# A change to a kernel

A Trainium2 kernel in Tile for eight cores. Each change is traced through the code before it is run; then its result is given, and at the end why.

## The inputs

From the reference program:

~~~python
kernel_name = 'mk_seq_postln_d1_jaxref_r4_b59cee'
_drawn_inputs = setup_float32
def setup_float32(seed: int=0):
    np.random.seed(seed)
    _w = jnp.asarray
    def _L0_attn_setup():
        import jax, jax.numpy as jnp
        import numpy as np
        IN_FEATURES = 512
        HEAD_NUM = 64
        D = IN_FEATURES // HEAD_NUM
        SCALE = float(np.sqrt(D))
        key = jax.random.key(0)
        ks = jax.random.split(key, 9)
        F = IN_FEATURES
        x = jax.random.normal(ks[0], (4, 256, F), dtype=jnp.float32)
        w = lambda k: jax.random.normal(k, (F, F), dtype=jnp.float32) * 0.02
        b = lambda k: jax.random.normal(k, (F,), dtype=jnp.float32) * 0.01
        return {'x': x, 'Wq': w(ks[1]), 'bq': b(ks[2]), 'Wk': w(ks[3]), 'bk': b(ks[4]), 'Wv': w(ks[5]), 'bv': b(ks[6]), 'Wo': w(ks[7]), 'bo': b(ks[8])}
    _L0_attn_in = _L0_attn_setup()
    def _L0_ffn_setup():
        import jax, jax.numpy as jnp
        import numpy as np
        TOPK = 6
        CAP = 256
        ROUTE_SCALE = 1.0
        key = jax.random.key(0)
        k = jax.random.split(key, 6)
        B, T, C = (2, 512, 512)
        E, H, HS = (64, 64, 128)
        std = 0.01
        return {'x': jax.random.normal(k[0], (B, T, C), jnp.float32), 'w_gate': jax.random.normal(k[1], (C, E), jnp.float32) * std, 'w_shared_up': jax.random.normal(k[2], (C, 2 * HS), jnp.float32) * std, 'w_shared_down': jax.random.normal(k[3], (HS, C), jnp.float32) * std, 'w_up': jax.random.normal(k[4], (E, C, 2 * H), jnp.float32) * std, 'w_down': jax.random.normal(k[5], (E, H, C), jnp.float32) * std}
    _L0_ffn_in = _L0_ffn_setup()
    _d = {'L0_attn_x': _L0_attn_in['x'], 'L0_attn_Wq': _L0_attn_in['Wq'], 'L0_attn_bq': _L0_attn_in['bq'], 'L0_attn_Wk': _L0_attn_in['Wk'], 'L0_attn_bk': _L0_attn_in['bk'], 'L0_attn_Wv': _L0_attn_in['Wv'], 'L0_attn_bv': _L0_attn_in['bv'], 'L0_attn_Wo': _L0_attn_in['Wo'], 'L0_attn_bo': _L0_attn_in['bo'], 'L0_ffn_w_gate': _L0_ffn_in['w_gate'], 'L0_ffn_w_shared_up': _L0_ffn_in['w_shared_up'], 'L0_ffn_w_shared_down': _L0_ffn_in['w_shared_down'], 'L0_ffn_w_up': _L0_ffn_in['w_up'], 'L0_ffn_w_down': _L0_ffn_in['w_down']}
    _x0 = _d['L0_attn_x']
    _d['L0_attn_x'] = jax.random.normal(jax.random.fold_in(jax.random.key(0), 1), (1, 2048, 512), dtype=_x0.dtype)
    del _x0
    return _d
def setup_float32(seed=0):
    import zlib
    import numpy as np
    out = dict(_drawn_inputs(seed))
    spreads = {}
    factors = {'L0_attn_Wq': 8.0,
     'L0_attn_bq': 8.0,
     'L0_attn_Wk': 8.0,
     'L0_attn_bk': 8.0,
     'L0_attn_Wv': 7.693,
     'L0_attn_bv': 8.0,
     'L0_attn_Wo': 6.288,
     'L0_attn_bo': 5.907,
     'L0_ffn_w_gate': 8.0,
     'L0_ffn_w_shared_up': 8.0,
     'L0_ffn_w_shared_down': 8.0,
     'L0_ffn_w_up': 8.0,
     'L0_ffn_w_down': 8.0}
    for name, (base, spread) in spreads.items():
        noise = np.random.default_rng([zlib.crc32(name.encode()), seed]).standard_normal(out[name].shape)
        drawn = base * np.exp(spread * noise) if base else spread * noise
        out[name] = jnp.asarray(drawn.astype(out[name].dtype))
    for name, factor in factors.items():
        out[name] = (out[name] * factor).astype(out[name].dtype)
    return out
def setup_inputs():
    return {k: jnp.asarray(v).astype(jnp.bfloat16) for k, v in setup_float32(0).items()}
~~~

## The kernel

This version passes the check below. Parts that the changes do not touch are left out, as marked.

~~~python
import heapq
import numpy as np
import concourse.bass as bass
import concourse.tile as tile
from concourse import mybir
D = mybir.dt
ACT = mybir.ActivationFunctionType
ALU = mybir.AluOpType
AX = mybir.AxisListType
GROUPS = [list(range(8))]
PSUM = bass.MemoryType.PSUM
def input_shard_spec():
    c8 = ("core_a", "core_b", "hbm")
    return {
        "L0_attn_Wq": (None, c8),
        "L0_attn_Wk": (None, c8),
        "L0_attn_Wv": (None, c8),
        "L0_attn_bq": (c8,),
        "L0_attn_bk": (c8,),
        "L0_attn_bv": (c8,),
    }
class Task:
    def __init__(self, eng, dur, fn, deps, prio, acq, rel, lat):
        self.eng, self.dur, self.fn, self.prio = eng, dur, fn, prio
        self.deps = [d for d in deps if d is not None]
        self.acq, self.rel, self.lat = acq, rel, lat
        self.end = None
class Plan:
    SAME = {"DVE": 0.13, "ACT": 0.13, "PE": 0.0}
    def __init__(self, res):
        self.tasks = []
        self.res = {k: [0.0] * v for k, v in res.items()}
    def add(self, eng, dur, fn, deps=(), prio=0, acq=None, rel=(), lat=0.0):
        t = Task(eng, dur, fn, deps, prio, acq, rel, lat)
        self.tasks.append(t)
        return t
    def order(self):
        pending = list(self.tasks)
        free = {}
        out = []
        while pending:
            cand = {}
            for t in pending:
                if any(d.end is None for d in t.deps):
                    continue
                r = max([d.end + d.lat + (self.SAME.get(t.eng, 0.0) if d.eng == t.eng else 0.2) for d in t.deps], default=0.0)
                if t.acq is not None:
                    pool = self.res[t.acq]
                    if not pool:
                        continue
                    r = max(r, min(pool))
                cand.setdefault(t.eng, []).append((max(r, 0.0 if t.eng[0] == "*" else free.get(t.eng, 0.0)), t))
            best = None
            for eng, lst in cand.items():
                s0 = min(s for s, _ in lst)
                s, t = min(((s, t) for s, t in lst if s <= s0 + (0.25 if t.prio < 25 else 1e-9)), key=lambda p: p[1].prio)
                if best is None or s < best[0]:
                    best = (s, t)
            assert best is not None, "no runnable step"
            s, t = best
            if t.acq is not None:
                self.res[t.acq].remove(min(self.res[t.acq]))
            t.start, t.end = s, s + t.dur
            free[t.eng] = t.end
            for r in t.rel:
                self.res[r].append(t.end + 0.15)
            pending.remove(t)
            out.append(t)
        return out
def kernel(tc, ins, outs):
    nc = tc.nc
    x = ins["L0_attn_x"][0]
    out = outs[0][0]
    SC = float(1.0 / np.sqrt(8.0))
    ET = mybir.EngineType
    sel_np = np.zeros((64, 128), np.float32)
    for r in range(8):
        sel_np[r * 8 : r * 8 + r, :] = 1.0
    sel_dram = nc.inline_tensor(sel_np, name="sel_table")
    slot_np = np.tile(np.arange(32, dtype=np.float32)[None, :] - 200.0, (128, 1))
    slot_dram = nc.inline_tensor(slot_np, name="slot_table")
    from contextlib import ExitStack
    with ExitStack() as es:
        cp = es.enter_context(tc.tile_pool(name="const", bufs=1))
        ptp = es.enter_context(tc.tile_pool(name="ptp", bufs=7))
        sm = es.enter_context(tc.tile_pool(name="small", bufs=2))
        wk = es.enter_context(tc.tile_pool(name="work", bufs=1))
        psA = es.enter_context(tc.tile_pool(name="psA", bufs=2, space=PSUM))
        psB = es.enter_context(tc.tile_pool(name="psB", bufs=3, space=PSUM))
        psC = es.enter_context(tc.tile_pool(name="psC", bufs=1, space=PSUM))
        es.enter_context(tc.manual_schedule(engines={ET.PE, ET.Activation, ET.DVE}))
        def bank(dt=D.float32, shape=(128, 512)):
            return psB.tile(list(shape), dt, tag="bank", name="bank")
        def big():
            return psA.tile([128, 1024], D.float32, tag="big", name="big")
        def accb():
            return psC.tile([128, 512], D.float32, tag="acc", name="acc")
        P = Plan({"bank": 3, "big": 2, "acc": 1, "pt": 7, "or": 4, "xg": 4})
        xsrc = x.rearrange("(t p) f -> p t f", p=128)
        xn = []
        for c in range(8):
            t = wk.tile([128, 2, 512], D.bfloat16, tag="xn", bufs=8, name=f"xn{c}")
# ... lines 103 to 105 left out
        wqk = cp.tile([128, 4, 128], D.bfloat16, name="wqk")
        wv = cp.tile([128, 4, 64], D.bfloat16, name="wv")
        nc.scalar.dma_start(out=wqk[:, :, 64:128], in_=ins["L0_attn_Wq"].rearrange("(p k) n -> p k n", k=4))
        nc.scalar.dma_start(out=wqk[:, :, 0:64], in_=ins["L0_attn_Wk"].rearrange("(p k) n -> p k n", k=4))
        bqk_b = cp.tile([128, 1], D.bfloat16, name="bqk_b")
# ... lines 111 to 113 left out
        bv_c = cp.tile([128, 64], D.bfloat16, name="bv_c")
        nc.scalar.dma_start(out=bv_c[:], in_=ins["L0_attn_bv"].rearrange("(o n) -> o n", o=1).to_broadcast([128, 64]))
        bo_c = cp.tile([128, 512], D.bfloat16, name="bo_c")
        nc.scalar.dma_start(out=bo_c[:], in_=ins["L0_attn_bo"].rearrange("(o n) -> o n", o=1).to_broadcast([128, 512]))
        identb = cp.tile([128, 128], D.bfloat16, name="identb")
        nc.gpsimd.memset(identb[:], 1.0)
# ... lines 120 to 123 left out
        wsrc = cp.tile([128, 512], D.bfloat16, name="wsrc")
        nc.vector.memset(wsrc[:], 0.0)
        Q2 = wk.tile([128, 2048], D.float16, tag="Q2", name="Q2")
        K2 = wk.tile([128, 2048], D.float16, tag="K2", name="K2")
        KB = wk.tile([128, 2, 512], D.float16, tag="KB", name="KB")
        vaug = wk.tile([128, 16, 65], D.float16, name="vaug")
        nc.vector.memset(vaug[:, :, 64:65], 1.0)
        identf = cp.tile([128, 128], D.float32, name="identf")
        nc.gpsimd.tensor_copy(identf[:], identb[:])
        onesb = cp.tile([128, 128], D.bfloat16, name="onesb")
        nc.gpsimd.memset(onesb[:], 1.0)
        ltri = cp.tile([128, 128], D.bfloat16, name="ltri")
# ... lines 136 to 140 left out
        eps = cp.tile([128, 1], D.float32, name="eps")
        nc.gpsimd.memset(eps[:], 1e-5)
        zz = cp.tile([128, 64], D.float32, name="zz")
        nc.gpsimd.memset(zz[:], 0.0)
        magic = cp.tile([128, 1], D.float32, name="magic")
        nc.gpsimd.memset(magic[:], 1.5)
        bqk = cp.tile([128, 1], D.float32, name="bqk")
        bqs = cp.tile([128, 1], D.float32, name="bqs")
        G = {}
        T = {}
        def step(key, eng, dur, fn, deps=(), **kw):
            T[key] = P.add(eng, dur, fn, [T[d] for d in deps], **kw)
            return T[key]
        def pec(cols):
            return cols * 0.00051
        for c in range(8):
            step(("x", c), f"*x{c}", 3.0 + 0.8 * c, lambda: None)
        def bias_fn():
            nc.vector.tensor_copy(bqk[:], bqk_b[:])
            nc.vector.tensor_scalar_mul(bqs[:], bqk[:], SC)
# ... lines 161 to 164 left out
        KLP, VMP, VMB = 26, 20, "bank"
        EVS = {(0,0),(0,1),(1,0),(1,1),(2,0),(2,1),(3,0),(3,1)}
        def EVD(c, half):
            return (c, half) in EVS
        def tr_fn(c, half):
            if half == 0:
                xT[c] = wk.tile([128, 4, 512], D.bfloat16, tag="xT", bufs=4, name=f"xT{c}")
            pt = psA.tile([128, 2048], D.bfloat16, tag="big", name="big")
            for j in range(2):
                for kt in range(4):
                    nc.tensor.transpose(
                        pt[:, (j * 4 + kt) * 128 : (j * 4 + kt) * 128 + 128],
                        xn[2 * c + half][:, j, :].rearrange("p (a k) -> p k a", k=4)[:, kt, :],
                        identb[:],
                    )
            G["tr", c, half] = pt
        def ev_fn(c, half):
            dst = xT[c][:, :, half * 256 : half * 256 + 256].rearrange("p k (j a) -> p j k a", j=2)
            src = G["tr", c, half][:, 0:1024].rearrange("p (j k a) -> p j k a", j=2, k=4)
            if EVD(c, half):
                nc.vector.tensor_copy(dst, src)
            else:
                nc.scalar.copy(dst, src)
        def qk_fn(c):
            pq = G["qk", c] = bank()
            for kt in range(4):
                nc.tensor.matmul(pq[:], lhsT=wqk[:, kt, :], rhs=xT[c][:, kt, :], start=(kt == 0), stop=(kt == 3))
        def v_fn(c):
            pv = G["v", c] = bank() if VMB == "bank" else big()
            for j in range(4):
                for kt in range(4):
                    nc.tensor.matmul(
                        pv[:, j * 64 : j * 64 + 64],
                        lhsT=xT[c][:, kt, j * 128 : j * 128 + 128],
                        rhs=wv[:, kt, :],
                        start=(j == 0 and kt == 0),
                        stop=(j == 3 and kt == 3),
                        skip_group_check=True,
                    )
        def cs(c):
            return slice(512 * c, 512 * c + 512)
        def kev_fn(c):
            nc.scalar.activation(K2[0:64, cs(c)], G["qk", c][0:64, :], ACT.Identity, bias=bqk[0:64, :])
        def kb_fn(c):
            nc.gpsimd.tensor_copy(KB[64:128, c // 2, :], K2[0:64, cs(c)])
        def klo_fn(c):
            nc.vector.scalar_tensor_tensor(
                out=K2[64:128, cs(c)], in0=G["qk", c][0:64, :], scalar=bqk[0:64, :], in1=K2[0:64, cs(c)],
                op0=ALU.add, op1=ALU.subtract,
            )
        def one_fn(c):
            nc.gpsimd.memset(K2[96:97, cs(c)], 1.0)
        def qev_fn(c):
            nc.scalar.activation(Q2[64:128, cs(c)], G["qk", c][64:128, :], ACT.Identity, scale=SC, bias=bqs[64:128, :])
        def qd_fn(c):
            if c == 0:
                nc.vector.tensor_scalar(
                    out=Q2[0:64, cs(c)], in0=G["qk", c][64:128, :], scalar1=SC, scalar2=bqs[64:128, :],
                    op0=ALU.mult, op1=ALU.add,
                )
            else:
                nc.gpsimd.tensor_copy(Q2[0:64, cs(c)], Q2[64:128, cs(c)])
        def vev_fn(c):
            nc.scalar.copy(
                vaug[:, 4 * c : 4 * c + 4, 0:64], G["v", c][:, 0:256].rearrange("p (j f) -> p j f", j=4)
            )
        for c in range(4):
            for half in range(2):
                deps = [("x", 2 * c + half)]
                step(("tr", c, half), "PE", pec(1024), lambda c=c, h=half: tr_fn(c, h), deps, prio=10 + c, acq="big")
                on_dve = EVD(c, half)
                step(
                    ("ev", c, half), "DVE" if on_dve else "ACT", 0.6 if on_dve else 0.9,
                    lambda c=c, h=half: ev_fn(c, h), [("tr", c, half)], prio=10 + c, rel=["big"],
                )
            ev = [("ev", c, 0), ("ev", c, 1)]
# ... lines 241 to 243 left out
            if c == 0:
                step(("qd", c), "DVE", 0.6, lambda c=c: qd_fn(c), [("qev", c)], prio=10 + c)
            else:
                step(("qd", c), "POOL", 0.55, lambda c=c: qd_fn(c), [("qev", c)], prio=20 + c)
            step(
                ("klo", c), "DVE", 0.6, lambda c=c: klo_fn(c), [("kev", c), ("qd", c)], prio=KLP + c, rel=["bank"]
            )
            step(("one", c), "POOL", 0.3, lambda c=c: one_fn(c), [("klo", c)], prio=24 + c)
            if c % 2 == 1:
                step(("kb", c), "POOL", 0.55, lambda c=c: kb_fn(c), [("kev", c)], prio=19 + c)
        for c in range(4):
            ev = [("ev", c, 0), ("ev", c, 1)]
            step(("vm", c), "PE", 0.6, lambda c=c: v_fn(c), ev + ["wl", ("qk", 3)], prio=VMP + c, acq=VMB)
            step(("vev", c), "ACT", 0.3, lambda c=c: vev_fn(c), [("vm", c)], prio=VMP + c, rel=[VMB])
        def lw_fn():
            wo_b = wk.tile([128, 4, 512], D.bfloat16, tag="xT", bufs=4, name="wo_b")
            nc.sync.dma_start(out=wo_b[:], in_=ins["L0_attn_Wo"].rearrange("(k p) n -> p k n", p=128))
            wg_b = cp.tile([128, 4, 64], D.bfloat16, name="wg_b")
            nc.sync.dma_start(out=wg_b[:], in_=ins["L0_ffn_w_gate"].rearrange("(p k) n -> p k n", k=4))
            sel = cp.tile([8, 128], D.float32, name="sel")
            nc.sync.dma_start(out=sel[:], in_=sel_dram[bass.ds(pid * 8, 8), :])
            slotf = cp.tile([128, 32], D.float32, name="slotf")
            nc.sync.dma_start(out=slotf[:], in_=slot_dram[:, :])
            slotb = cp.tile([128, 32], D.bfloat16, name="slotb")
            nc.gpsimd.tensor_copy(slotb[:], slotf[:])
            G.update(slotb=slotb)
            xo = [cp.tile([128, 512], D.bfloat16, name=f"xo{h}") for h in range(2)]
            for h in range(2):
                nc.sync.dma_start(out=xo[h][:], in_=x[bass.ds(pid * 128 + h * 1024, 128), :])
            wsu = cp.tile([128, 4, 256], D.bfloat16, name="wsu")
            nc.sync.dma_start(out=wsu[:], in_=ins["L0_ffn_w_shared_up"].rearrange("(p k) n -> p k n", k=4))
            wsd = cp.tile([128, 512], D.bfloat16, name="wsd")
            nc.sync.dma_start(out=wsd[:], in_=ins["L0_ffn_w_shared_down"][:, :])
            wu, wd = [], []
            for g in range(8):
                t = cp.tile([128, 8, 4, 128], D.bfloat16, name=f"wu{g}")
# ... lines 280 to 283 left out
            for g in range(4):
                t = cp.tile([128, 8, 512], D.bfloat16, name=f"wd{g}")
# ... lines 286 to 290 left out
            wo = [wk.tile([128, 2, 512], D.float32r, tag="wo", bufs=2, name=f"wo{i}") for i in range(2)]
            for i in range(2):
                nc.gpsimd.tensor_copy(wo[i][:], wo_b[:, 2 * i : 2 * i + 2, :])
            wg = cp.tile([128, 4, 64], D.float32, name="wg")
            nc.gpsimd.tensor_copy(wg[:], wg_b[:])
            selb = cp.tile([8, 128], D.bfloat16, name="selb")
            nc.gpsimd.tensor_copy(selb[:], sel[:])
            xob = [cp.tile([128, 512], D.float32, name=f"xob{h}") for h in range(2)]
# ... lines 299 to 302 left out
        feats = [wk.tile([128, 8, 64], D.float32, tag="or", bufs=4, name=f"feats{h}") for h in range(2)]
        fr = [wk.tile([128, 8, 64], D.float32, tag="or", bufs=4, name=f"fr{h}") for h in range(2)]
        mx = cp.tile([128, 16, 2], D.float32, name="mx")
        P1E = 0
        CH = [(0, 2), (2, 3), (5, 3), (8, 3), (11, 3), (14, 2)]
        def p1_mm(j, u):
            ps = G["p1", j, u] = big()
            nc.tensor.matmul(
                ps[:, 0:512], lhsT=Q2[0:64, j * 128 : j * 128 + 128], rhs=K2[0:64, 1024 * u : 1024 * u + 512],
                start=True, stop=True,
            )
            nc.tensor.matmul(
                ps[:, 512:1024], lhsT=Q2[64:128, j * 128 : j * 128 + 128], rhs=KB[64:128, u, :],
                start=True, stop=True,
            )
        def p1_red(j, u):
            nc.vector.tensor_reduce(out=mx[:, j, u : u + 1], in_=G["p1", j, u][:], axis=AX.X, op=ALU.max)
# ... lines 320 to 326 left out
        def mr_red(c):
            j0, n = CH[c]
            G["m4", c] = sm.tile([128, 4], D.bfloat16, tag="m4", name="m4")
            nc.vector.tensor_reduce(out=G["m4", c][:, 0:n], in_=mx[:, j0 : j0 + n, :], axis=AX.X, op=ALU.max)
        def mr_tr(c):
            pm = G["pm", c] = bank(D.bfloat16, (128, 1024))
            for j in range(CH[c][1]):
                nc.tensor.transpose(pm[0:1, j * 128 : j * 128 + 128], G["m4", c][:, j : j + 1], identb[:])
        def mr_ev(c):
            j0, n = CH[c]
            nc.scalar.mul(Q2[96:97, j0 * 128 : (j0 + n) * 128], G["pm", c][0:1, 0 : n * 128], -1.0)
        def s_fn(c, tt):
            j0, n = CH[c]
            ps = G["s", c, tt] = bank()
            nc.tensor.matmul(
                ps[:, 0 : n * 128], lhsT=K2[:, tt * 128 : tt * 128 + 128],
                rhs=Q2[:, j0 * 128 : (j0 + n) * 128], start=True, stop=True,
            )
        def e_fn(c, tt):
            n = CH[c][1]
            pt = G["pt", c, tt] = ptp.tile([128, 384], D.float16, tag="pt", name="pt")
            nc.scalar.activation(pt[:, 0 : n * 128], G["s", c, tt][:, 0 : n * 128], ACT.Exp)
# ... lines 349 to 361 left out
        def n_fn(c):
            j0, n = CH[c]
            accv = G["acc", c][:, 0 : n * 65].rearrange("p (j f) -> p j f", j=n)
            rc = sm.tile([128, 4, 1], D.float32, tag="rc", name="rc")
            nc.vector.reciprocal(rc[:, 0:n], accv[:, :, 64:65])
            nc.vector.tensor_tensor(
                out=feats[c // 3][:, j0 % 8 : j0 % 8 + n, :],
                in0=accv[:, :, 0:64],
                in1=rc[:, 0:n].to_broadcast([128, n, 64]),
                op=ALU.mult,
            )
        def nb_fn(c):
            j0, n = CH[c]
            f = feats[c // 3][:, j0 % 8 : j0 % 8 + n, :]
            nc.gpsimd.tensor_tensor(out=f, in0=f, in1=bv_c[:].unsqueeze(1).to_broadcast([128, n, 64]), op=ALU.add)
# ... lines 377 to 400 left out
        def a2a_fn(h):
            with tc.collective(replica_groups=GROUPS, shared_outs=[fr[h][:]], sems=1) as cc:
                (r,) = cc.sems
                inc = cc.remote_dma_broadcast_einops(fr[h][:], feats[h][:], remote_sem=r, rearrange="R p S f -> S p R f")
                cc.wait_inc(r, inc, acquire=[fr[h][:]])
        for h in range(2):
            step(("a2a", h), "*cc", 3.0 + (2.0 if h == 0 else 0.5), lambda h=h: a2a_fn(h), [("nb", 3 * h + i) for i in range(3)])
        x1 = [cp.tile([128, 512], D.float32, name=f"x1_{h}") for h in range(2)]
        x1T = [cp.tile([128, 4, 128], D.bfloat16, name=f"x1T{h}") for h in range(2)]
        def pbank(h):
            return big() if h == 0 else bank()
        def pa_tr(h):
            pf = G["pf", h] = pbank(h)
            fv = fr[h][:].rearrange("p r f -> p (r f)")
            for kt in range(4):
                nc.tensor.transpose(pf[:, kt * 128 : kt * 128 + 128], fv[:, kt * 128 : kt * 128 + 128], identf[:])
        def pa_ev(h):
            G["fT", h] = sm.tile([128, 4, 128], D.float32r, tag="fx", bufs=1, name="fT")
            nc.scalar.copy(G["fT", h][:], G["pf", h][:, 0:512].rearrange("p (k a) -> p k a", k=4))
        def pa_wo(h):
            pw = G["pw", h] = pbank(h)
            for kt in range(4):
                nc.tensor.matmul(pw[:, 0:512], lhsT=G["fT", h][:, kt, :], rhs=G["wo"][kt // 2][:, kt % 2, :], start=(kt == 0), stop=(kt == 3))
        def pa_add(h):
            G["y", h] = sm.tile([128, 512], D.float32, tag="y", bufs=1, name="y")
            nc.vector.tensor_tensor(out=G["y", h][:], in0=G["pw", h][:, 0:512], in1=G["xo"][h][:], op=ALU.add)
        def ln_stats(key, src):
            st = sm.tile([128, 6], D.float32, tag="lnst", name="st")
            nc.vector.bn_stats(out=st[:], in_=src())
            G["mv", key] = sm.tile([128, 2], D.float32, tag="lnmv", name="mv")
            nc.vector.bn_aggr(out=G["mv", key][:], in_=st[:])
        def ln_newton(key):
            rs = G["rs", key] = sm.tile([128, 1], D.float32, tag="lnrs", name="rs")
            ve = G["ve", key] = sm.tile([128, 1], D.float32, tag="lnve", name="ve")
            nc.vector.tensor_scalar_add(ve[:], G["mv", key][:, 1:2], 1e-5)
            ri = rs[:].bitcast(D.int32)
            nc.vector.tensor_scalar(out=ri, in0=ve[:].bitcast(D.int32), scalar1=1, scalar2=None, op0=ALU.logical_shift_right)
            nc.vector.tensor_scalar(out=ri, in0=ri, scalar1=-1.0, scalar2=float(0x5F3759DF), op0=ALU.mult, op1=ALU.add)
        def ln_newton2(key):
            rs, ve = G["rs", key], G["ve", key]
            w = sm.tile([128, 1], D.float32, tag="lnw", name="w")
            for _ in range(3):
                nc.gpsimd.tensor_tensor(out=w[:], in0=rs[:], in1=rs[:], op=ALU.mult)
                nc.gpsimd.tensor_tensor(out=w[:], in0=w[:], in1=ve[:], op=ALU.mult)
                nc.gpsimd.tensor_scalar(out=w[:], in0=w[:], scalar1=-0.5, scalar2=1.5, op0=ALU.mult, op1=ALU.add)
                nc.gpsimd.tensor_tensor(out=rs[:], in0=rs[:], in1=w[:], op=ALU.mult)
        def ln_sqrt(key):
            G["sd", key] = sm.tile([128, 1], D.float32, tag="lnsd", name="sd")
            nc.scalar.activation(G["sd", key][:], G["mv", key][:, 1:2], ACT.Sqrt, bias=eps[:])
        def ln_recip(key):
            G["rs", key] = sm.tile([128, 1], D.float32, tag="lnrs", name="rs")
            nc.vector.reciprocal(G["rs", key][:], G["sd", key][:])
        def ln_norm(key, dst, src):
            nc.vector.tensor_scalar(
                out=dst, in0=src, scalar1=G["mv", key][:, 0:1], scalar2=G["rs", key][:],
                op0=ALU.subtract, op1=ALU.mult,
            )
        def pb_tr(h):
            px = G["px", h] = pbank(h)
            for kt in range(4):
                nc.tensor.transpose(
                    px[:, kt * 128 : kt * 128 + 128],
                    x1[h][:].rearrange("p (a k) -> p k a", k=4)[:, kt, :],
                    identf[:],
                )
        def pb_ev1(h):
            nc.scalar.copy(x1T[h][:], G["px", h][:, 0:512].rearrange("p (k a) -> p k a", k=4))
        def pb_ev2(h):
            G["xf", h] = sm.tile([128, 4, 128], D.float32, tag="fx", bufs=1, name="xf")
            nc.vector.tensor_copy(G["xf", h][:], G["px", h][:, 0:512].rearrange("p (k a) -> p k a", k=4))
        def pg_mm(h):
            pg = G["pg", h] = pbank(h)
            for kt in range(4):
                nc.tensor.matmul(
                    pg[:, 0:64], lhsT=G["xf", h][:, kt, :], rhs=G["wg"][:, kt, :], start=(kt == 0), stop=(kt == 3)
                )
        msk = [cp.tile([128, 64], D.bfloat16, name=f"msk{h}") for h in range(2)]
        wgt = [cp.tile([128, 64], D.float32, name=f"wgt{h}") for h in range(2)]
        cnt = [cp.tile([1, 64], D.bfloat16, name=f"cnt{h}") for h in range(2)]
        cntr = [cp.tile([8, 64], D.bfloat16, name=f"cntr{h}") for h in range(2)]
        def g_tanh(h):
            G["gs", h] = sm.tile([128, 64], D.float32, tag="gs", name="gs")
            nc.scalar.activation(G["gs", h][:], G["pg", h][:, 0:64], ACT.Tanh, scale=0.5)
        def g_top(h):
            s = G["gs", h]
            nc.vector.tensor_scalar(out=s[:], in0=s[:], scalar1=0.5, scalar2=0.5, op0=ALU.mult, op1=ALU.add)
            t8 = sm.tile([128, 8], D.float32, tag="t8", name="t8")
            nc.vector.max(out=t8[:], in_=s[:])
            gt = sm.tile([128, 64], D.float32, tag="ggt", name="ggt")
            ngt = sm.tile([128, 1], D.float32, tag="gngt", name="gngt")
            nc.vector.tensor_scalar(out=gt[:], in0=s[:], scalar1=t8[:, 5:6], scalar2=None, op0=ALU.is_gt)
            eq = sm.tile([128, 64], D.float32, tag="geq", name="geq")
            nc.vector.tensor_scalar(out=eq[:], in0=s[:], scalar1=t8[:, 5:6], scalar2=None, op0=ALU.is_equal)
            nc.vector.tensor_reduce(out=ngt[:], in_=gt[:], axis=AX.X, op=ALU.add)
            pre = sm.tile([128, 64], D.float32, tag="gpre", name="gpre")
# ... lines 496 to 503 left out
        def g_wgt(h):
            s = G["gs", h]
            ws = sm.tile([128, 1], D.float32, tag="gws", name="gws")
            nc.vector.tensor_tensor(out=s[:], in0=s[:], in1=msk[h][:], op=ALU.mult)
            nc.vector.tensor_reduce(out=ws[:], in_=s[:], axis=AX.X, op=ALU.add)
            nc.vector.reciprocal(ws[:], ws[:])
            nc.vector.tensor_scalar_mul(wgt[h][:], s[:], ws[:])
        def c_mm(h):
            G["pc", h] = pbank(h)
            nc.tensor.matmul(G["pc", h][0:1, 0:64], lhsT=onesb[:, 0:1], rhs=msk[h][:], start=True, stop=True)
        def c_ev(h):
            nc.scalar.copy(cnt[h][:], G["pc", h][0:1, 0:64])
        def c_ag(h):
            with tc.collective(replica_groups=GROUPS, shared_outs=[cntr[h][:]], sems=1) as cc:
                (r,) = cc.sems
                inc = cc.remote_dma_broadcast_einops(cntr[h][:], cnt[h][:], remote_sem=r, repeat="R p e -> S (R p) e")
                cc.wait_inc(r, inc, acquire=[cntr[h][:]])
        def g2_mm(h):
            pp = G["pp", h] = pbank(h)
            nc.tensor.matmul(pp[:, 0:64], lhsT=ltri[:], rhs=msk[h][:], start=True, stop=False)
            if h == 1:
                nc.tensor.matmul(pp[:, 0:64], lhsT=onesb[0:8, :], rhs=cntr[0][:], start=False, stop=False)
            nc.tensor.matmul(pp[:, 0:64], lhsT=G["selb"][:], rhs=cntr[h][:], start=False, stop=True)
        def grouped(t):
            return t[:].rearrange("p (Q b i) -> p Q i b", Q=8, b=2)
        def natural(t):
            return t.rearrange("p (Q i b) -> p Q i b", Q=8, b=2)
        wf = [cp.tile([128, 64], D.float32, name=f"wf{h}") for h in range(2)]
        wfg = [cp.tile([128, 64], D.bfloat16, name=f"wfg{h}") for h in range(2)]
        def g2_wf(h):
            nc.vector.scalar_tensor_tensor(
                out=wf[h][:], in0=G["pp", h][:, 0:64], scalar=256.0, in1=wgt[h][:], op0=ALU.is_lt, op1=ALU.mult
            )
            nc.vector.tensor_copy(grouped(wfg[h]), natural(wf[h][:]))
        loc = [cp.tile([128, 64], D.float32, name=f"loc{h}") for h in range(2)]
        locg = [cp.tile([128, 64], D.bfloat16, name=f"locg{h}") for h in range(2)]
        flag = [cp.tile([1, 1], D.int32, name=f"flag{h}") for h in range(2)]
        def gl_mm(h):
            G["pl", h] = pbank(h)
            nc.tensor.matmul(G["pl", h][:, 0:64], lhsT=ltri[:], rhs=msk[h][:], start=True, stop=True)
        def gl_m(h):
            nc.vector.scalar_tensor_tensor(
                out=loc[h][:], in0=G["pl", h][:, 0:64], scalar=-200.0, in1=msk[h][:], op0=ALU.add, op1=ALU.mult
            )
            nc.vector.tensor_copy(grouped(locg[h]), natural(loc[h][:]))
        def flag_fn(h):
            fm = sm.tile([1, 1], D.float32, tag="fm", name="fm")
            nc.vector.tensor_reduce(out=fm[:], in_=cnt[h][:], axis=AX.X, op=ALU.max)
            nc.vector.tensor_copy(flag[h][:], fm[:])
        for h in range(2):
            p0 = 20 if h == 0 else 22
            PB = "big" if h == 0 else "bank"
            step(("pa_tr", h), "PE", 0.84, lambda h=h: pa_tr(h), [("a2a", h)] + [("p1r", 12, 1)] * (h == 0), prio=p0, acq=PB)
            step(("pa_ev", h), "ACT", 0.48, lambda h=h: pa_ev(h), [("pa_tr", h)], prio=p0, rel=[PB])
            step(("pa_wo", h), "PE", pec(2048), lambda h=h: pa_wo(h), [("pa_ev", h), "lw"], prio=p0, acq=PB)
            step(("pa_add", h), "DVE", 0.6, lambda h=h: pa_add(h), [("pa_wo", h)], prio=p0, rel=[PB])
            step(("l1s", h), "DVE", 0.75, lambda h=h: ln_stats(("a", h), lambda: G["y", h][:]), [("pa_add", h)], prio=p0)
            if h == 0:
                step(("l1q", h), "DVE", 0.5, lambda h=h: ln_newton(("a", h)), [("l1s", h)], prio=p0)
                step(("l1r", h), "POOL", 2.0, lambda h=h: ln_newton2(("a", h)), [("l1q", h)], prio=p0)
            else:
                step(("l1q", h), "ACT", 2.8, lambda h=h: ln_sqrt(("a", h)), [("l1s", h)], prio=p0)
                step(("l1r", h), "DVE", 0.2, lambda h=h: ln_recip(("a", h)), [("l1q", h)], prio=p0)
            step(("l1n", h), "DVE", 0.6, lambda h=h: ln_norm(("a", h), x1[h][:], G["y", h][:]), [("l1r", h)], prio=p0)
            step(("pb_tr", h), "PE", 0.84, lambda h=h: pb_tr(h), [("l1n", h)], prio=p0, acq=PB)
            step(("pb_e1", h), "ACT", 0.48, lambda h=h: pb_ev1(h), [("pb_tr", h)], prio=p0)
            step(("pb_e2", h), "DVE", 0.6, lambda h=h: pb_ev2(h), [("pb_e1", h)], prio=p0, rel=[PB])
            step(("pg", h), "PE", 0.5, lambda h=h: pg_mm(h), [("pb_e2", h), "lw"], prio=p0, acq=PB)
            step(("gtanh", h), "ACT", 0.15, lambda h=h: g_tanh(h), [("pg", h)], prio=p0, rel=[PB])
            step(("gtop", h), "DVE", 1.8, lambda h=h: g_top(h), [("gtanh", h)], prio=p0)
            step(("gwgt", h), "DVE", 0.8, lambda h=h: g_wgt(h), [("gtop", h)], prio=p0)
            step(("cmm", h), "PE", 0.05, lambda h=h: c_mm(h), [("gtop", h)], prio=p0, acq=PB)
            step(("cev", h), "ACT", 0.1, lambda h=h: c_ev(h), [("cmm", h)], prio=p0, rel=[PB])
            step(("cag", h), "*cc", 3.0, lambda h=h: c_ag(h), [("cev", h)])
            step(
                ("g2mm", h), "PE", 0.15, lambda h=h: g2_mm(h), [("cag", h), ("cag", 0)], prio=p0, acq=PB
            )
            step(("g2wf", h), "DVE", 0.2, lambda h=h: g2_wf(h), [("g2mm", h), ("gwgt", h)], prio=p0, rel=[PB])
            step(("glmm", h), "PE", 0.05, lambda h=h: gl_mm(h), [("gtop", h)], prio=p0, acq=PB)
            step(("glm", h), "DVE", 0.4, lambda h=h: gl_m(h), [("glmm", h)], prio=p0, rel=[PB])
            step(("flag", h), "DVE", 0.35, lambda h=h: flag_fn(h), [("cev", h)], prio=p0)
        Hs = [cp.tile([128, 128], D.bfloat16, name=f"Hs{h}") for h in range(2)]
        x1b = [cp.tile([128, 512], D.bfloat16, name=f"x1b{h}") for h in range(2)]
        hT = [cp.tile([128, 8, 128], D.bfloat16, name=f"hT{h}") for h in range(2)]
        oh, ohw, xg, oT = {}, {}, {}, {}
        def x1b_fn(h):
            nc.gpsimd.tensor_copy(x1b[h][:], x1[h][:])
        def oh_fn(h, q):
            if q % 2 == 0:
                oh[h, q // 2] = wk.tile([128, 32, 32], D.bfloat16, tag="xn", bufs=8, name=f"oh{h}{q}")
            nc.vector.tensor_tensor(
                out=oh[h, q // 2][:, 16 * (q % 2) : 16 * (q % 2) + 16, :],
                in0=locg[h][:, 16 * q : 16 * q + 16].unsqueeze(2).to_broadcast([128, 16, 32]),
                in1=G["slotb"][:].unsqueeze(1).to_broadcast([128, 16, 32]), op=ALU.is_equal,
            )
        def ohw_fn(h, k):
            ohw[h, k] = wk.tile([128, 32, 32], D.bfloat16, tag="xn", bufs=8, name=f"ohw{h}{k}")
            nc.gpsimd.tensor_tensor(
                out=ohw[h, k][:], in0=oh[h, k][:],
                in1=wfg[h][:, 32 * k : 32 * k + 32].unsqueeze(2).to_broadcast([128, 32, 32]), op=ALU.mult,
            )
        def ga_fn(h, q, k2):
            if k2 == 0:
                xg[h, q] = wk.tile([128, 4, 512], D.bfloat16, tag="xT", bufs=4, name=f"xg{h}{q}")
            ps = G["ga", h, q, k2] = big()
            for i in range(2):
                nc.tensor.matmul(
                    ps[:, 512 * i : 512 * i + 512],
                    lhsT=x1b[h][:].rearrange("p (a k) -> p k a", k=4)[:, 2 * k2 + i, :],
                    rhs=oh[h, q // 2][:, 16 * (q % 2) : 16 * (q % 2) + 16, :].rearrange("p e s -> p (e s)"),
                    start=True, stop=True,
                )
        def ge_fn(h, q, k2):
            dst = xg[h, q][:, 2 * k2 : 2 * k2 + 2, :].rearrange("p k s -> p (k s)")
            (nc.scalar.copy if k2 == 0 else nc.vector.tensor_copy)(dst, G["ga", h, q, k2][:])
        def um_fn(h, q):
            ps = G["u", h, q] = bank()
            for g in range(4):
                Q, b = 2 * q + g // 2, g % 2
                for kt in range(4):
                    for i in range(4):
                        e = 8 * Q + 2 * i + b
                        o = (4 * g + i) * 32
                        nc.tensor.matmul(
                            ps[32 * i : 32 * i + 32, 128 * g : 128 * g + 128], lhsT=xg[h, q][:, kt, o : o + 32],
                            rhs=G["wu"][e // 8][:, e % 8, kt, :],
                            start=(g == 0 and kt == 0), stop=(g == 3 and kt == 3), skip_group_check=True,
                        )
        def ua_fn(h, q):
            sg = G["sg", h, q] = sm.tile([128, 4, 64], D.bfloat16, tag="sg", bufs=3, name="sg")
            nc.scalar.activation(sg[:], G["u", h, q][:].rearrange("p (g n) -> p g n", g=4)[:, :, 0:64], ACT.Silu)
        def ux_fn(h, q):
            hq = G["hq", h, q] = sm.tile([128, 4, 64], D.bfloat16, tag="hq", bufs=2, name="hq")
            nc.vector.tensor_tensor(
                out=hq[:], in0=G["u", h, q][:].rearrange("p (g n) -> p g n", g=4)[:, :, 64:128], in1=G["sg", h, q][:],
                op=ALU.mult,
            )
        def ht_fn(h, q):
            pt = G["ht", h, q] = bank(D.bfloat16, (128, 1024))
            for k in range(2):
                nc.tensor.transpose(
                    pt[:, 128 * k : 128 * k + 128],
                    G["hq", h, q][:, 2 * k : 2 * k + 2, :].rearrange("p g n -> p (g n)"), identb[:],
                )
        def he_fn(h, q):
            nc.vector.tensor_copy(
                hT[h][:, 2 * q : 2 * q + 2, :].rearrange("p k s -> p (k s)"), G["ht", h, q][:, 0:256]
            )
        def dm_fn(h, Q):
            ps = G["d", h, Q] = big()
            for b in range(2):
                for i in range(4):
                    nc.tensor.matmul(
                        ps[32 * i : 32 * i + 32, 512 * b : 512 * b + 512],
                        lhsT=hT[h][64 * b : 64 * b + 64, Q, 32 * i : 32 * i + 32],
                        rhs=G["wd"][Q // 2][64 * b : 64 * b + 64, 4 * (Q % 2) + i, :],
                        start=True, stop=True, skip_group_check=True,
                    )
        def de_fn(h, Q):
            o = G["or", h, Q] = wk.tile([128, 1024], D.bfloat16, tag="or", bufs=4, name="orr")
            (nc.scalar.copy if DEA(Q) else nc.vector.tensor_copy)(o[:], G["d", h, Q][:])
        def DEA(Q):
            return Q % 4 != 3
        def ot_fn(h, k):
            pt = G["ot", h, k] = bank(D.bfloat16, (128, 1024))
            w = ohw[h, k][:].rearrange("p e s -> p (e s)")
            for g in range(8):
                nc.tensor.transpose(pt[:, 128 * g : 128 * g + 128], w[:, 128 * g : 128 * g + 128], identb[:])
        def oe_fn(h, k):
            if k == 0:
                oT[h] = wk.tile([128, 16, 128], D.bfloat16, tag=("Q2", "K2")[h], name=f"oT{h}")
            nc.vector.tensor_copy(
                oT[h][:, 8 * k : 8 * k + 8, :].rearrange("p g t -> p (g t)"), G["ot", h, k][:]
            )
        def cm_fn(h, Q):
            if Q == 0:
                G["po", h] = accb()
                nc.tensor.matmul(G["po", h][:], lhsT=Hs[h][:], rhs=G["wsd"][:], start=True, stop=False)
            for b in range(2):
                nc.tensor.matmul(
                    G["po", h][:], lhsT=oT[h][:, 2 * Q + b, :], rhs=G["or", h, Q][:, 512 * b : 512 * b + 512],
                    start=False, stop=(Q == 7 and b == 1),
                )
        def us_mm(h):
            ps = G["us", h] = bank()
            for which in range(2):
                for kt in range(4):
                    nc.tensor.matmul(
                        ps[:, which * 128 : which * 128 + 128], lhsT=G["wsu"][:, kt, which * 128 : which * 128 + 128],
                        rhs=x1T[h][:, kt, :],
                        start=(which == 0 and kt == 0), stop=(which == 1 and kt == 3), skip_group_check=True,
                    )
        def us_act(h):
            sg = G["sgs", h] = sm.tile([128, 4, 64], D.bfloat16, tag="sg", bufs=3, name="sg")
            nc.scalar.activation(sg[:, 0:2, :].rearrange("p a b -> p (a b)"), G["us", h][:, 128:256], ACT.Silu)
        def us_mul(h):
            nc.vector.tensor_tensor(
                out=Hs[h][:], in0=G["us", h][:, 0:128], in1=G["sgs", h][:, 0:2, :].rearrange("p a b -> p (a b)"),
                op=ALU.mult,
            )
        ovw = cp.tile([128, 64], D.float32, name="ovw")
        ovs = cp.tile([128, 128], D.bfloat16, name="ovs")
        ovh = cp.tile([128, 128], D.bfloat16, name="ovh")
        def over_fn(h):
            rv = nc.values_load(
                flag[h][:], engines={ET.PE, ET.Activation, ET.DVE}, min_val=0, max_val=128,
                skip_runtime_bounds_check_because="a count of 128 tokens' selections of one expert",
            )
            with tc.If(rv > 32):
                nc.vector.scalar_tensor_tensor(
                    out=ovw[:], in0=loc[h][:], scalar=-168.0, in1=wf[h][:], op0=ALU.is_ge, op1=ALU.mult
                )
                nc.vector.tensor_tensor(out=ovw[:], in0=ovw[:], in1=msk[h][:], op=ALU.mult)
                ps = accb()
                for e in range(64):
                    b = e % 2
                    for kt in range(4):
                        nc.tensor.matmul(
                            ps[:, 0:128], lhsT=G["wu"][e // 8][:, e % 8, kt, :], rhs=x1T[h][:, kt, :],
                            start=(kt == 0), stop=(kt == 3),
                        )
                    nc.scalar.activation(ovs[64:128, :], ps[0:64, 0:128], ACT.Silu)
                    nc.vector.tensor_tensor(
                        out=ovh[64 * b : 64 * b + 64, :], in0=ps[64:128, 0:128], in1=ovs[64:128, :], op=ALU.mult
                    )
                    nc.tensor.matmul(
                        ps[:], lhsT=ovh[64 * b : 64 * b + 64, :],
                        rhs=G["wd"][e // 16][64 * b : 64 * b + 64, (e % 16) // 2, :], start=True, stop=True,
                    )
                    nc.vector.scalar_tensor_tensor(
                        out=x1[h][:], in0=ps[:], scalar=ovw[:, e : e + 1], in1=x1[h][:], op0=ALU.mult, op1=ALU.add
                    )
        def l2_add(h):
            G["y2", h] = sm.tile([128, 512], D.float32, tag="y", bufs=1, name="y")
            nc.vector.tensor_tensor(out=G["y2", h][:], in0=G["po", h][:], in1=x1[h][:], op=ALU.add)
        def l2_norm(h, q):
            og = G["og", h, q] = cp.tile([128, 256], D.bfloat16, name=f"og{h}{q}")
            ln_norm(("b", h), og[:], G["y2", h][:, 256 * q : 256 * q + 256])
        def fin(h, q):
            tag = "wo" if h == 0 else ("Q2", "K2")[q]
            o = wk.tile([128, 8, 256], D.bfloat16, tag=tag, bufs=2 if h == 0 else 1, name=f"oall{h}{q}")
            with tc.collective(replica_groups=GROUPS, shared_outs=[o[:]], sems=1) as cc:
                (r,) = cc.sems
                inc = cc.remote_dma_broadcast_einops(o[:], G["og", h, q][:], remote_sem=r, repeat="R p f -> S p R f")
                cc.wait_inc(r, inc, acquire=[o[:]])
            dst = out[h * 1024 : (h + 1) * 1024, 256 * q : 256 * q + 256].rearrange("(r p) f -> p r f", p=128)
            for i in range(2):
                nc.sync.dma_start(out=dst[:, 4 * i : 4 * i + 4], in_=o[:, 4 * i : 4 * i + 4])
        last_e = ("e", 5, 15)
        for h in range(2):
            p0 = 200 + 100 * h
            step(("x1b", h), "POOL", 0.65, lambda h=h: x1b_fn(h), [("l1n", h)], prio=20)
            step(("usm", h), "PE", pec(1024), lambda h=h: us_mm(h), [("pb_e1", h), ("e", 5, 10)], prio=p0 + 40, acq="bank")
            step(("usa", h), "ACT", 0.2, lambda h=h: us_act(h), [("usm", h), last_e], prio=p0 + 40)
            step(("usx", h), "DVE", 0.2, lambda h=h: us_mul(h), [("usa", h)], prio=p0 + 40, rel=["bank"])
            for q in range(4):
                step(("oh", h, q), "DVE", 0.6, lambda h=h, q=q: oh_fn(h, q), [("glm", h), "lw", ("tr", 3, 1)], prio=p0)
                for k2 in range(2):
                    step(
                        ("ga", h, q, k2), "PE", pec(1024), lambda h=h, q=q, k2=k2: ga_fn(h, q, k2),
                        [("oh", h, q), ("x1b", h), "lw"],
                        prio=p0 + 1 + q, acq="big",
                    )
                    step(
                        ("ge", h, q, k2), "ACT" if k2 == 0 else "DVE", 0.92 if k2 == 0 else 1.13,
                        lambda h=h, q=q, k2=k2: ge_fn(h, q, k2), [("ga", h, q, k2)] + ([("um", 0, q)] if h else []),
                        prio=p0 + 1 + q, rel=["big"],
                    )
                step(
                    ("um", h, q), "PE", 1.15, lambda h=h, q=q: um_fn(h, q), [("ge", h, q, 0), ("ge", h, q, 1)],
                    prio=p0 + 1 + q, acq="bank",
                )
                step(("ua", h, q), "ACT", 0.28, lambda h=h, q=q: ua_fn(h, q), [("um", h, q), last_e], prio=p0 + 1 + q)
                step(("ux", h, q), "DVE", 0.35, lambda h=h, q=q: ux_fn(h, q), [("ua", h, q)], prio=p0 + 1 + q, rel=["bank"])
                step(("ht", h, q), "PE", 0.14, lambda h=h, q=q: ht_fn(h, q), [("ux", h, q)], prio=p0 + 1 + q, acq="bank")
                step(("he", h, q), "DVE", 0.22, lambda h=h, q=q: he_fn(h, q), [("ht", h, q)], prio=p0 + 1 + q, rel=["bank"])
            for k in range(2):
                step(
                    ("ohw", h, k), "POOL", 1.1, lambda h=h, k=k: ohw_fn(h, k),
                    [("g2wf", h), ("oh", h, 2 * k), ("oh", h, 2 * k + 1)], prio=p0,
                )
                step(
                    ("ot", h, k), "PE", 0.55, lambda h=h, k=k: ot_fn(h, k), [("ohw", h, k)], prio=p0 + 20, acq="bank"
                )
                step(
                    ("oe", h, k), "DVE", 0.62, lambda h=h, k=k: oe_fn(h, k), [("ot", h, k), ("s", 5, 15)],
                    prio=p0 + 20, rel=["bank"],
                )
            step(
                ("over", h), "*ov", 0.0, lambda h=h: over_fn(h),
                [("flag", h), ("g2wf", h), last_e] + ([("l2a", 0)] if h else []), lat=0.5,
            )
            for Q in range(8):
                step(("dm", h, Q), "PE", 0.35, lambda h=h, Q=Q: dm_fn(h, Q), [("he", h, Q // 2)], prio=p0 + 10 + Q, acq="big")
                step(
                    ("de", h, Q), "ACT" if DEA(Q) else "DVE", 0.92 if DEA(Q) else 1.13, lambda h=h, Q=Q: de_fn(h, Q),
                    [("dm", h, Q)], prio=p0 + 10 + Q, acq="or", rel=["big"],
                )
                step(
                    ("cm", h, Q), "PE", pec(1024) + (0.27 if Q == 0 else 0.0), lambda h=h, Q=Q: cm_fn(h, Q),
                    [("de", h, Q), ("oe", h, Q // 4)] + ([("cm", h, Q - 1)] if Q else [("usx", h), ("over", h)]),
                    prio=p0 + 30 + Q, acq="acc" if Q == 0 else None, rel=["or"],
                )
            step(("l2a", h), "DVE", 0.6, lambda h=h: l2_add(h), [("cm", h, 7)], prio=7, rel=["acc"])
            step(("l2s", h), "DVE", 0.75, lambda h=h: ln_stats(("b", h), lambda: G["y2", h][:]), [("l2a", h)], prio=7)
            step(("l2q", h), "ACT", 2.8, lambda h=h: ln_sqrt(("b", h)), [("l2s", h)], prio=7)
            step(("l2r", h), "DVE", 0.2, lambda h=h: ln_recip(("b", h)), [("l2q", h)], prio=7)
            for q in range(2):
                step(("l2n", h, q), "DVE", 0.35, lambda h=h, q=q: l2_norm(h, q), [("l2r", h)], prio=7)
                step(("fin", h, q), "*cc", 7.0, lambda h=h, q=q: fin(h, q), [("l2n", h, q), ("s", 5, 15)])
        wps = accb()
        for _ in range(8):
            nc.tensor.matmul(wps[:], lhsT=wsrc[:, 0:128], rhs=wsrc[:], start=True, stop=True)
        seq = P.order()
        pe_end = 0.0
        for t in seq:
            if t.eng == "PE":
                gap = t.start - pe_end
                if pe_end > 0.0 and t.start < T["av", 0, 0].start and gap > 0.35:
                    for _ in range(int((gap - 0.08) / 0.27)):
                        nc.tensor.matmul(wps[:], lhsT=wsrc[:, 0:128], rhs=wsrc[:], start=True, stop=True)
                pe_end = t.end
            t.fn()
~~~

## The check

Each version is built for the chip and then run in the instruction-level simulator with its race detector on. The run must end, and the outputs must be finite and agree with the reference within bounds. A version can fail by a data race, a semaphore race, a deadlock, NaN or inf, wrong values, a read of memory that it has not written, or a refusal by the build. The simulator fills memory that was never written with NaN and refuses most reads of bytes that still belong to an earlier tile. Tile gives a tile its slot at its first write; tiles of one tag take their slots in the order in which the code first writes them, while other ready work may be reordered; a deadlock over slots is found when the kernel is built.

## Change 1, to the kernel above

~~~diff
--- before.py
+++ after.py
@@ -7,6 +7,7 @@
 ACT = mybir.ActivationFunctionType
 ALU = mybir.AluOpType
 AX = mybir.AxisListType
+SLOTS = 32
 GROUPS = [list(range(8))]
 PSUM = bass.MemoryType.PSUM
 def input_shard_spec():
@@ -78,6 +79,7 @@
         sel_np[r * 8 : r * 8 + r, :] = 1.0
     sel_dram = nc.inline_tensor(sel_np, name="sel_table")
     slot_np = np.tile(np.arange(32, dtype=np.float32)[None, :] - 200.0, (128, 1))
+    slot_np[:, SLOTS:] = 999.0
     slot_dram = nc.inline_tensor(slot_np, name="slot_table")
     from contextlib import ExitStack
     with ExitStack() as es:
@@ -702,37 +704,47 @@
                 op=ALU.mult,
             )
         ovw = cp.tile([128, 64], D.float32, name="ovw")
-        ovs = cp.tile([128, 128], D.bfloat16, name="ovs")
-        ovh = cp.tile([128, 128], D.bfloat16, name="ovh")
         def over_fn(h):
             rv = nc.values_load(
                 flag[h][:], engines={ET.PE, ET.Activation, ET.DVE}, min_val=0, max_val=128,
                 skip_runtime_bounds_check_because="a count of 128 tokens' selections of one expert",
             )
-            with tc.If(rv > 32):
+            with tc.If(rv > SLOTS):
                 nc.vector.scalar_tensor_tensor(
-                    out=ovw[:], in0=loc[h][:], scalar=-168.0, in1=wf[h][:], op0=ALU.is_ge, op1=ALU.mult
+                    out=ovw[:], in0=loc[h][:], scalar=SLOTS - 200.0, in1=wf[h][:], op0=ALU.is_ge, op1=ALU.mult
                 )
                 nc.vector.tensor_tensor(out=ovw[:], in0=ovw[:], in1=msk[h][:], op=ALU.mult)
-                ps = accb()
-                for e in range(64):
-                    b = e % 2
+                ps = big()
+                acc = accb()
+                for g in range(16):
                     for kt in range(4):
                         nc.tensor.matmul(
-                            ps[:, 0:128], lhsT=G["wu"][e // 8][:, e % 8, kt, :], rhs=x1T[h][:, kt, :],
+                            ps[:, 0:512].rearrange("p (e n) -> p e n", e=4), lhsT=x1T[h][:, kt, :],
+                            rhs=G["wu"][g // 2][:, 4 * (g % 2) : 4 * (g % 2) + 4, kt, :],
                             start=(kt == 0), stop=(kt == 3),
                         )
-                    nc.scalar.activation(ovs[64:128, :], ps[0:64, 0:128], ACT.Silu)
+                    u = ps[:, 0:512].rearrange("p (e n) -> p e n", e=4)
+                    sg = sm.tile([128, 4, 64], D.bfloat16, tag="sg", bufs=3, name="sg")
+                    nc.scalar.activation(sg[:], u[:, :, 0:64], ACT.Silu)
+                    ov = sm.tile([128, 4, 64], D.float32, tag="ov", bufs=1, name="ov")
+                    nc.vector.tensor_tensor(out=ov[:], in0=u[:, :, 64:128], in1=sg[:], op=ALU.mult)
                     nc.vector.tensor_tensor(
-                        out=ovh[64 * b : 64 * b + 64, :], in0=ps[64:128, 0:128], in1=ovs[64:128, :], op=ALU.mult
+                        out=ov[:], in0=ov[:], in1=ovw[:, 4 * g : 4 * g + 4].unsqueeze(2).to_broadcast([128, 4, 64]),
+                        op=ALU.mult,
                     )
-                    nc.tensor.matmul(
-                        ps[:], lhsT=ovh[64 * b : 64 * b + 64, :],
-                        rhs=G["wd"][e // 16][64 * b : 64 * b + 64, (e % 16) // 2, :], start=True, stop=True,
-                    )
-                    nc.vector.scalar_tensor_tensor(
-                        out=x1[h][:], in0=ps[:], scalar=ovw[:, e : e + 1], in1=x1[h][:], op0=ALU.mult, op1=ALU.add
-                    )
+                    for k in range(2):
+                        nc.tensor.transpose(
+                            ps[:, 512 + 128 * k : 640 + 128 * k], ov[:, 2 * k : 2 * k + 2, :].rearrange("p e n -> p (e n)"),
+                            identf[:],
+                        )
+                    oh2 = sm.tile([128, 2, 128], D.bfloat16, tag="ov2", bufs=1, name="ov2")
+                    nc.vector.tensor_copy(oh2[:].rearrange("p k t -> p (k t)"), ps[:, 512:768])
+                    for k in range(2):
+                        nc.tensor.matmul(
+                            acc[:], lhsT=oh2[:, k, :], rhs=G["wd"][g // 4][:, 2 * (g % 4) + k, :],
+                            start=(g == 0 and k == 0), stop=(g == 15 and k == 1),
+                        )
+                nc.vector.tensor_tensor(out=x1[h][:], in0=acc[:], in1=x1[h][:], op=ALU.add)
         def l2_add(h):
             G["y2", h] = sm.tile([128, 512], D.float32, tag="y", bufs=1, name="y")
             nc.vector.tensor_tensor(out=G["y2", h][:], in0=G["po", h][:], in1=x1[h][:], op=ALU.add)
@@ -791,7 +803,8 @@
                 )
             step(
                 ("over", h), "*ov", 0.0, lambda h=h: over_fn(h),
-                [("flag", h), ("g2wf", h), last_e] + ([("l2a", 0)] if h else []), lat=0.5,
+                [("flag", h), ("g2wf", h), ("x1b", h), last_e, ("l2a", 0) if h else ("n", 5)], lat=0.5,
+                acq="big", rel=["big"],
             )
             for Q in range(8):
                 step(("dm", h, Q), "PE", 0.35, lambda h=h, Q=Q: dm_fn(h, Q), [("he", h, Q // 2)], prio=p0 + 10 + Q, acq="big")
~~~

### Trace

1. Hunks in order.
- `SLOTS = 32`, a constant. `slot_np[:, SLOTS:] = 999.0` touches the 32-column slot table.
- `ovs` and `ovh` (256 bytes each per partition) go.
- The threshold becomes `rv > SLOTS`, and the scalar `SLOTS - 200.0`.
- The body of the `If` is rewritten: `ps = big()` (two banks), `acc = accb()` (one bank), 16 groups of four experts; tiles of tag "sg" (3 slots), "ov" and "ov2" (1 slot each); a single add to `x1[h]` at the end.
- The "over" step gains dependencies ("x1b", h) and, for h=0, ("n", 5), plus `acq="big", rel=["big"]`.

2. Constants. The table is 32 wide, so `slot_np[:, 32:]` is empty and nothing changes. `SLOTS - 200.0` is -168.0, the old scalar. Both are neutral.

3. First matmul, shapes. lhsT is `x1T[h][:, kt, :]`, [128,128], tokens as columns. rhs is `G["wu"][g // 2][:, 4 * (g % 2) : ... + 4, kt, :]`, [128,4,128]. The output is 128 tokens by 512 columns, exactly one 2 KiB bank, the first half of `ps`. Experts: g=0 reads wu[0] entries 0..3; g=7 reads wu[3] entries 4..7, which are experts 28..31; g=15 reads wu[7] entries 4..7, experts 60..63. The old index was `e // 8, e % 8`, so these agree. The operands are simply swapped, so tokens lie on partitions.

4. Gate and up halves. The old code put Silu on product rows 0:64 and multiplied by rows 64:128. The new columns `u[:, :, 0:64]` and `u[:, :, 64:128]` are the same halves, as `ua_fn` and `ux_fn` use them. The DVE product has one PSUM input and one SBUF input, which the PSUM page allows. The weight `ovw[:, 4*g : 4*g+4]` is in natural expert order, since `loc` and `wf` are natural and only `locg` and `wfg` are regrouped. Scaling before the linear down projection equals scaling after it.

5. Transposes. `ov[:, 2*k : 2*k+2, :]` flattens to 128 columns, (expert parity, n). After the transpose, partition 64*b+n holds expert 4g+2k+b. Both `ov` and `identf` are float32 and so is `ps`, so dtypes match. Columns 512..639 and 640..767 lie in the second bank of `ps`; neither crosses a bank.

6. Down projection. The old operand for e is `wd[e // 16][64*b : ..., (e % 16) // 2]`. With e=4g+2k+b: e//16 = g//4 and (e%16)//2 = 2*(g%4)+k. For g=0, k=1 that is wd[0] entry 1, experts 2 and 3; for g=7, k=0, wd[1] entry 6, experts 28 and 29; for g=15, k=1, wd[3] entry 7, experts 62 and 63. Full 128-partition contraction adds both parities. Correct.

7. Does any `start` damage an open group? The `acc` chain of 32 matmuls opens once, at g=0,k=0, and closes at g=15,k=1. The matmuls in between write `ps`, in other banks. The Trainium skill's PSUM page says first_mm clears bits only in its own bank and the quadrants written. The `kt` chain in bank 0 closes before the transposes in bank 1. The sums survive.

8. Could two engines meet in one bank? ACT reads bank 0, then DVE reads it after needing `sg`; the next group's first matmul overwrites it, a tracked WAR. The DVE copy from bank 1 precedes the next transposes. Tile supplies these waits, and row tiles never differ, since every operand spans 128 partitions. No race.

9. "ov" and "ov2" have one slot. At g=1 the first write of `ov` waits for g=0's transposes, already earlier on PE; `oh2` waits for g=0's down matmuls, also earlier. No cycle inside the body. Both tiles are fully written before being read, `sg` too.

10. Is "acc" free? For h=0 the dependency ("n", 5) places the block after chunk 5's normalisation; the line naming that step is left out, though `n_fn` is printed and the last chunk is 5. For h=1, `l2a` of 0 has read `po`. `cm(h, 0)` depends on "over", so its accumulator comes later.

11. Is "big" free? `order` lets "over" run only when the list is non-empty, so a slot's releaser is already emitted. Question: can the planner starve it? `cm(h,0)` needs "over"; four `de` could hold all "or" while two `dm` hold both "big", and the assertion would fire. For h=0, "over" needs only `n` of chunk 5 and earlier results, while `dm(0,4)` needs the um, ua, ux, ht, he chain after `last_e`. For h=1, all four "or" would have to be held by h=1 before `l2a(0)`, and h=1 has priority numbers 100 higher. `l2a` has priority 7. Possible in structure, not indicated by the numbers.

12. "sg" is shared with `ua_fn` and `us_act`, three slots, and the planner does not count it. If three were written with their DVE readers all behind the `If`, ACT would wait inside it for ever. That needs all three "bank" slots held by um and usm with no `ux` or `usx` emitted. `ua` tasks take 0.28 each and `ux` becomes ready 0.2 after its own `ua`; for h=0 "over" starts no earlier than 0.2 after chunk 5's `n`, leaving DVE a chance to start one first. Not excluded by a line, but narrow.

13. Space. Tag by tag, the printed tiles give about: wk 61472, const 133536, ptp 5376, small 11008, in all 211392 bytes per partition after the change. The SBUF page's usable figure is about 208 KiB, so about 1,400 remain for unseen tiles. The change adds 1536 and removes 512, a net 1024. The old version left about 2,450, so unseen tiles between about 1,400 and about 2,450 would be needed for a refusal. The g_top remainder is unseen, and one more [128,64] float32 pair would be 512.

14. x1 ordering. `x1b` now precedes the block, so routed tokens take the unmodified `x1`; `x1T` was copied earlier on the gate's chain. `l2a` follows through `cm`. The final add reads `acc` from PSUM and `x1` from SBUF, legal.

15. Weighing. Index maps, accumulation and orders close. What remains is the planner or "sg" cycle (steps 11, 12) and the tight space total, all merely possible. The riskiest new access is the down matmul reading `oh2` against `wd`; `2 * (g % 4) + k` closes it. The forecast is a pass.

Verdict before the run: it passes the check (chance of passing: 73 in 100).

### Result

The version deadlocked.

~~~text
concourse.bass_interp.DeadlockException: Deadlock detected!
Tile sg_2383 (needed by I-2374, BassTileConditionalBlock from kernel.py::712) is waiting for a slot of tag 'sg' (without tag= or offset=, a tile's tag is its name) of pool 'small' (bufs=3); only 2 of that tag's slots are held (by sg_2165, sg_2367), but this control-flow block can't start until as many are free as its body uses.
If the tiles on a line above must be live at the same time, raise bufs= for their tag or give some of them another tag.
Core 0, ins I-2621, InstMatmult from kernel.py::629 deadlocked waiting for instruction I-2374, BassTileConditionalBlock from kernel.py::712 to start in instruction I-2621
Core 0, ins I-2622, InstMatmult from kernel.py::629 deadlocked waiting for instruction I-2621, InstMatmult from kernel.py::629 to start in instruction I-2622
Core 0, ins I-2623, InstMatmult from kernel.py::629 deadlocked waiting for instruction I-2621, InstMatmult from kernel.py::629 to start in instruction I-2623
Core 0, ins I-2625, InstMatmult from kernel.py::629 deadlocked waiting for instruction I-2621, InstMatmult from /op
~~~

## Trying a fix

Step 12 found it, with too high a threshold: sg_2165 and sg_2367 hold two of three slots, yet I-2374, the `If`, must reserve its body's slots before starting. Their DVE readers follow it. I-2621 in `um_fn` merely queues behind. Building Silu in `ov` removes sg_2383 without new space.

~~~diff
--- before.py
+++ after.py
@@ -725,8 +725,7 @@
                         )
                     u = ps[:, 0:512].rearrange("p (e n) -> p e n", e=4)
-                    sg = sm.tile([128, 4, 64], D.bfloat16, tag="sg", bufs=3, name="sg")
-                    nc.scalar.activation(sg[:], u[:, :, 0:64], ACT.Silu)
                     ov = sm.tile([128, 4, 64], D.float32, tag="ov", bufs=1, name="ov")
-                    nc.vector.tensor_tensor(out=ov[:], in0=u[:, :, 64:128], in1=sg[:], op=ALU.mult)
+                    nc.scalar.activation(ov[:], u[:, :, 0:64], ACT.Silu)
+                    nc.vector.tensor_tensor(out=ov[:], in0=u[:, :, 64:128], in1=ov[:], op=ALU.mult)
                     nc.vector.tensor_tensor(
                         out=ov[:], in0=ov[:], in1=ovw[:, 4 * g : 4 * g + 4].unsqueeze(2).to_broadcast([128, 4, 64]),
~~~

The body now makes tiles only of tags "ov", "ov2", "big" and "acc". The first two belong to it alone; the planner reserves one "big", and the dependencies free "acc". ACT writes all of `ov` before DVE multiplies it in place, element by element, in float32. No byte is added. Group g+1's Silu waits for group g's transposes, earlier on PE. What remains is a fault hidden behind the deadlock, in space or in the body's values. Chance of passing: 86 in 100.

The patched version passed the check.

The run confirms that the deadlock is gone and that "big", "acc" and the space total hold in the check; the patched version was not run on a chip. The patch cures the fault and gives up no part of the change. "Their DVE readers follow it" is an inference: the message places neither reader, and one behind the block would suffice if the body needs all three slots. No printed message shows whether any core took the arm of `rv > SLOTS`, so the pass alone does not show that the values the body computes are right.

## Why change 1 failed

The rule comes from the message: a control-flow block cannot start until as many slots of a tag are free as its body uses. One slot of "sg" was free, so the refusal shows that the body counts for more than one, likely for all three.

The dependencies of "over" reach neither ("ux", h, q) nor ("usx", h) of its own `h`. Before the change, `ovs` and `ovh` were const tiles made outside the block; the only tile that its body made was `accb()`'s.

On a chip. The build stops while the instructions are being ordered, so no program exists and nothing reaches a chip.

The trace in hindsight. Step 12 found the tag and the right kind of cycle, then set the condition too high: "If three were written with their DVE readers all behind the `If`". It assumed that the block starts and takes slots one at a time, as straight-line code does. Its demand for "all three "bank" slots" was wrong in the same way.

Its chance for DVE "to start one first" does not empty the tag. `ua`, `ux`, `usa` and `usx` of the block's own `h` are unordered against "over", and `order` emits "over" by start time, with no account of "sg". The printed lines `tag="sg", bufs=3` in three functions and the dependency list of "over" showed this.

Step 9 checked "ov" and "ov2" only from inside the body, which suffices because no printed code outside the body uses those tags; "sg" is shared. Step 11's planner cycle did not fire: the patched version keeps `acq="big"` and builds. Step 13's space doubt is also closed, since the patched version keeps both added tiles and fits.

To carry over. When tiles move into an `If` body, check for each tag whether code outside shares it, and count the outside tiles that can be written before the block while their last use comes after it. The slots that those tiles leave must cover the body's whole demand at its start; one spare slot is not enough for a body that counts for more than one.
